# A change to a kernel

A Trainium2 kernel in raw Bass. Each change is traced through the code before it is run; then its result is given, and at the end why.

## The inputs

From the reference program:

~~~python
kernel_name = 'mk_seq_preln_d1_jaxref_r2_b5c8cb'
~~~

The reference program's inputs, by name, type and shape:

~~~text
L0_attn_x: float32 [4, 2048, 512]
L0_attn_conv_w: float32 [512, 1, 4]
L0_attn_conv_b: float32 [512]
L0_attn_Win: float32 [512, 80]
L0_attn_b_in: float32 [80]
L0_attn_Wout: float32 [16, 512]
L0_attn_b_out: float32 [512]
L0_attn_A_log: float32 [16]
L0_ffn_w_router: float32 [512, 64]
L0_ffn_b_router: float32 [64]
L0_ffn_we_gate: float32 [64, 512, 256]
L0_ffn_we_up: float32 [64, 512, 256]
L0_ffn_we_down: float32 [64, 256, 512]
L0_ffn_ws_gate: float32 [512, 256]
L0_ffn_ws_up: float32 [512, 256]
L0_ffn_ws_down: float32 [256, 512]
~~~

## The kernel

This version passes the check below. Parts that the changes do not touch are left out, as marked.

~~~python
from contextlib import ExitStack
import concourse.bass as bass
from concourse import mybir
ALU = mybir.AluOpType
ACT = mybir.ActivationFunctionType
AX = mybir.AxisListType
F32 = mybir.dt.float32
F32R = mybir.dt.float32r
BF16 = mybir.dt.bfloat16
I32 = mybir.dt.int32
U32 = mybir.dt.uint32
P = 128
B, L, D = 4, 2048, 512
T = B * L
DC = D // P
N_STATE, TAPS = 16, 4
PROJ = 3 * N_STATE
E, F, TOPK = 64, 256, 8
FC = F // P
GROUPS, TOP_GROUPS = 8, 4
GSIZE = E // GROUPS
ROUTED_SCALE = 2.5
LN_EPS = 1e-5
A_EPS = 1e-4
ROW = D + E
NB = T // P
TILES = T * TOPK // P + E
TABLE = (TILES // P + 1) * P
SUB = 4
WSLOTS = 4
UNROLL, SHORT = 8, 4
NEG = -3.0e38
class Shared:
    pass
def after(eng, sem, count):
    if not isinstance(count, int) or count > 0:
        eng.wait_ge(sem, count)
# ... lines 38 to 42 left out
def constants(nc, k):
    with ExitStack() as ctx:
        ahead_i = ctx.enter_context(nc.sbuf_tensor("ahead_i", [NB, NB], I32))
        ahead = ctx.enter_context(nc.sbuf_tensor("ahead", [NB, NB], F32))
        left_i = ctx.enter_context(nc.sbuf_tensor("left_i", [NB, P], I32))
        row_i = ctx.enter_context(nc.sbuf_tensor("row_i", [P, TABLE], I32))
        rank_i = ctx.enter_context(nc.sbuf_tensor("rank_i", [P, TABLE], I32))
        slot_i = ctx.enter_context(nc.sbuf_tensor("slot_i", [NB, P], I32))
        block_i = ctx.enter_context(nc.sbuf_tensor("block_i", [NB, 1], I32))
        block_f = ctx.enter_context(nc.sbuf_tensor("block_f", [NB, 1], F32))
        in_group = ctx.enter_context(nc.sbuf_tensor("in_group", [NB, 1], F32))
        is_first = ctx.enter_context(nc.sbuf_tensor("is_first", [NB, 1], F32))
        step = ctx.enter_context(nc.sbuf_tensor("step", [NB, 1], F32))
        made = ctx.enter_context(nc.semaphore("consts_made"))
        cleared = ctx.enter_context(nc.semaphore("consts_cleared"))
        dve_made = ctx.enter_context(nc.semaphore("consts_dve_made"))
        R = B * N_STATE
        block = ctx.enter_context(nc.Block())
        @block.gpsimd
        def _(pool):
            nc.gpsimd.memset(k.bias_raw[:], 0.0).then_inc(cleared, 1)
            nc.gpsimd.memset(k.ident[:], 0.0).then_inc(cleared, 1)
            nc.gpsimd.memset(k.tri[:], 1.0).then_inc(cleared, 1)
            nc.gpsimd.memset(k.neg_tri[:], -1.0).then_inc(cleared, 1)
            nc.gpsimd.memset(k.nhalf[:], -0.5)
            nc.gpsimd.memset(k.euler[:], 2.718281828459045)
            nc.gpsimd.iota(ahead_i[:], [[1, NB]], base=0, channel_multiplier=-1).then_inc(made, 1)
            nc.gpsimd.iota(left_i[:], [[0, P]], base=NB, channel_multiplier=-1).then_inc(made, 1)
            nc.gpsimd.iota(slot_i[:], [[1, P]], base=0, channel_multiplier=0).then_inc(made, 1)
            nc.gpsimd.iota(block_i[:], [[0, 1]], base=0, channel_multiplier=1).then_inc(made, 1)
            nc.gpsimd.iota(row_i[:], [[1, TABLE]], base=0, channel_multiplier=0).then_inc(made, 1)
            nc.gpsimd.iota(rank_i[:], [[P, TABLE]], base=0, channel_multiplier=1).then_inc(made, 1)
            nc.gpsimd.iota(k.tile_i[:], [[P, TILES // P + 1]], base=0, channel_multiplier=1).then_inc(made, 1)
            pool.wait_ge(cleared, 4)
            nc.gpsimd.affine_select(out=k.ident[:], in_=k.ident[:], compare_op=ALU.not_equal, fill=1.0,
                                    base=0, pattern=[[-1, P]], channel_multiplier=1).then_inc(made, 1)
            for tri in (k.tri, k.neg_tri):
                nc.gpsimd.affine_select(out=tri[:], in_=tri[:], compare_op=ALU.is_ge, fill=0.0,
                                        base=0, pattern=[[1, P]], channel_multiplier=-1).then_inc(made, 1)
        @block.vector
        def _(dve):
            nc.vector.memset(k.zeros[:], 0.0).then_inc(dve_made, 1)
            nc.vector.memset(k.wout_raw[:], 0.0).then_inc(dve_made, 1)
            nc.vector.memset(k.last_weight[:], 1.0)
            dve.wait_ge(made, 7)
            nc.vector.tensor_scalar(ahead[:], ahead_i[:], 0.0, None, ALU.max)
            nc.vector.tensor_copy(k.left[:], left_i[:])
            nc.vector.tensor_copy(k.slot_row[:], slot_i[:])
            nc.vector.tensor_copy(k.tile_row[:], row_i[:])
            nc.vector.tensor_copy(k.rank_row[:], rank_i[:])
            nc.vector.tensor_copy(k.tile_f[:], k.tile_i[:])
            nc.vector.tensor_copy(block_f[:], block_i[:])
            dve.drain()
            nc.vector.tensor_scalar(k.last_weight[:, P - 1:P], k.rank_row[:, 0:1], 1.0, None, ALU.add)
            nc.vector.tensor_copy(k.ahead[:], ahead[:])
            nc.vector.tensor_scalar(k.is_ahead[:], ahead[:], 1.0, None, ALU.min)
            nc.vector.tensor_scalar(block_i[:], block_i[:], SUB - 1, None, ALU.bitwise_and)
            nc.vector.tensor_scalar(is_first[:], block_f[:], 0.0, float((SUB - 1) * L - P), ALU.is_equal, ALU.mult)
            dve.drain()
            nc.vector.tensor_copy(in_group[:], block_i[:])
            dve.drain()
            nc.vector.tensor_scalar(step[:], in_group[:], 0.0, float(P - SUB * L), ALU.is_equal, ALU.mult)
            dve.drain()
            nc.vector.scalar_tensor_tensor(out=step[:], in0=step[:], scalar=float(L), in1=is_first[:], op0=ALU.add,
                                           op1=ALU.add)
            dve.drain()
            nc.vector.tensor_copy(k.ranks[:, :, P + 1], step[:].to_broadcast([NB, E]))
        @block.sync
        def _(sp):
            sp.wait_ge(dve_made, 1)
            sp.dma_start(k.router_bias[:], k.b_router.partition_broadcast(P)).then_inc(k.wout_loaded, 16)
            sp.dma_start(k.rows[T:T + P, :], k.zeros[:]).then_inc(k.zeros_stored, 16)
            sp.dma_start(k.out[T:T + P, :], k.zeros[:, 0:D]).then_inc(k.zeros_stored, 16)
def ssm_inputs(nc, k):
    QT = 4
    QL = L // QT
    HB = 64
    with ExitStack() as ctx:
        def sb(name, shape, dt=F32):
            return ctx.enter_context(nc.sbuf_tensor(name, shape, dt))
        def ps(name, shape, dt=F32):
            return ctx.enter_context(nc.psum_tensor(name, shape, dt))
        def sem(name):
            return ctx.enter_context(nc.semaphore("a_" + name))
# ... lines 127 to 168 left out
        NT = L // P
        H = L // 2
# ... lines 171 to 211 left out
        def _(pool):
            with pool.Fori(0, B * QT // 2) as n:
                for half in range(2):
                    pool.wait_ge(var_ready, 2 * n + half + 1)
                    nc.gpsimd.tensor_tensor(rstd[:, half], var_eps[:], k.nhalf[:], ALU.pow).then_inc(rstd_ready, 1)
# ... lines 217 to 333 left out
        def _(act):
# ... lines 335 to 340 left out
            act.dma_start(b_pair[N_STATE:PROJ, :], k.b_in[N_STATE:5 * N_STATE].rearrange("(n j) -> n j", j=2)) \
                .then_inc(w_loaded, 16)
            for j, w in enumerate((k.ws_gate, k.ws_up)):
                act.dma_start(k.w_gu[:, j, :, :], w.rearrange("(p c) f -> p c f", c=DC)).then_inc(k.shared_loaded, 16)
            act.dma_start(k.w_down[:], k.ws_down.rearrange("(p c) d -> p c d", c=FC)).then_inc(k.shared_loaded, 16)
# ... lines 346 to 405 left out
def scan_states(nc, k):
    R = B * N_STATE
    H = L // 2
    with ExitStack() as ctx:
        def sb(name, shape, dt=F32):
            return ctx.enter_context(nc.sbuf_tensor("s_" + name, shape, dt))
        def sem(name):
            return ctx.enter_context(nc.semaphore("s_" + name))
# ... lines 414 to 449 left out
        def _(sp):
            for at in range(0, P, N_STATE):
                sp.dma_start(a_log[at:at + N_STATE, :], k.A_log.unsqueeze(1)).then_inc(a_loaded, 16)
            def load(j, half, sem):
                rows = k.proj[half, j].rearrange("b n l -> (b n) l")
                for late in range(2):
                    sp.dma_start(part[R * late:R * late + R, j - 1, half, :],
                                 rows[:, H * late:H * late + H]).then_inc(sem, 16)
            sp.wait_ge(k.last_stored, 16 * 4)
            for j in (1, 2):
                for half in range(2):
                    load(j, half, loaded_bc)
            sp.wait_ge(k.zeros_stored, 32)
        @block.gpsimd
        def _(pool):
            nc.gpsimd.memset(half_col[:], 0.5)
            nc.gpsimd.memset(minus_one[:], -1.0)
            pool.wait_ge(a_loaded, P)
            nc.gpsimd.tensor_tensor(e_a[:], k.euler[:], a_log[:], ALU.pow).then_inc(exp_ready, 1)
            pool.drain()
            nc.gpsimd.memset(k.states[R:P, 1, :].bitcast(F32), 1.0)
            pool.drain()
            pool.wait_ge(w_high_ready, 2)
            nc.gpsimd.tensor_tensor(k.wout_low[0:R], k.wout_raw[0:R], k.wout_high[0:R].bitcast(F32), ALU.subtract)
            pool.drain()
            nc.gpsimd.tensor_tensor(k.wout_low[R + 32:P], k.bias_raw[R + 32:P], k.wout_low[R + 32:P].bitcast(F32),
                                    ALU.subtract)
            pool.drain()
            pool.wait_ge(loaded_bc, 16 * 8)
            for x in range(2):
                nc.gpsimd.tensor_tensor(part[:, x, 0, :], part[:, x, 0, :], part[:, x, 1, :],
                                        ALU.add).then_inc(bc_ready, 1)
        @block.scalar
        def _(act):
            act.wait_ge(delta_ready, 1)
            nc.scalar.activation(t0[:], delta[:], ACT.Abs)
            act.drain()
            nc.scalar.activation(t1[:], t0[:], ACT.Sigmoid).then_inc(act_step, 1)
            act.drain()
            nc.scalar.activation(t2[:], t1[:], ACT.Ln).then_inc(log_ready, 1)
            act.drain()
            nc.scalar.activation(t3[:], t2[:], ACT.Sigmoid).then_inc(log_ready, 1)
            act.wait_ge(k.wout_loaded, 16 * (4 * B + 1))
            nc.scalar.copy(k.wout_high[:], k.wout_raw[:]).then_inc(w_high_ready, 1)
            nc.scalar.copy(k.wout_low[R:P], k.bias_raw[R:P]).then_inc(w_high_ready, 1)
            act.wait_ge(softplus_ready, 1)
            act.wait_ge(small_ready, 2)
            nc.scalar.activation(t1[:], t0[:], ACT.Sigmoid, scale=neg_e_a[:]).then_inc(act_step, 1)
            nc.scalar.activation(t2[:], t0[:], ACT.Identity, scale=sixth[:], bias=half_col[:]).then_inc(affine_ready, 1)
            act.drain()
            nc.scalar.activation(t4[:], t1[:], ACT.Identity, scale=2.0, bias=minus_one[:]).then_inc(affine_ready, 1)
            act.wait_ge(product_ready, 1)
            nc.scalar.activation(t2[:], t2[:], ACT.Identity, scale=is_small[:], bias=is_small[:]).then_inc(affine_ready, 1)
            for late in range(2):
                act.wait_ge(states_made, late + 1)
                for copy in range(2):
                    nc.scalar.copy(k.states[0:R, copy, H * late:H * late + H],
                                   t3[0:R, :] if late == 0 else t0[0:R, :]).then_inc(high_ready, 1)
# ... lines 508 to 514 left out
            nc.vector.tensor_tensor(k.w_down_low[:], k.w_down[:], k.w_down_high[:].bitcast(F32), ALU.subtract)
            v.wait_ge(exp_ready, 1)
            nc.vector.tensor_scalar(is_big[:], e_a[:], A_EPS, None, ALU.is_ge)
            nc.vector.tensor_scalar(is_small[:], e_a[:], A_EPS, None, ALU.is_lt)
            nc.vector.tensor_scalar(neg_e_a[:], e_a[:], -1.0, None, ALU.mult).then_inc(small_ready, 1)
            nc.vector.tensor_scalar(neg_small[:], e_a[:], A_EPS, -1.0, ALU.min, ALU.mult)
            v.drain()
            nc.vector.tensor_tensor(a_safe[:], e_a[:], is_small[:], ALU.max)
            nc.vector.tensor_scalar(sixth[:], neg_small[:], 1.0 / 6.0, None, ALU.mult).then_inc(small_ready, 1)
            v.drain()
            nc.vector.reciprocal(scale_big[:], a_safe[:])
            v.drain()
            nc.vector.tensor_scalar(scale_big[:], scale_big[:], is_big[:], -1.0, ALU.mult, ALU.mult)
            v.wait_ge(log_ready, 2)
            nc.vector.reciprocal(t4[:], t3[:])
            v.drain()
            nc.vector.scalar_tensor_tensor(out=t4[:], in0=t4[:], scalar=-1.0, in1=t1[:], op0=ALU.add, op1=ALU.mult)
            v.drain()
            nc.vector.scalar_tensor_tensor(out=t4[:], in0=t4[:], scalar=-1.0, in1=t2[:], op0=ALU.add, op1=ALU.add)
            v.drain()
            nc.vector.scalar_tensor_tensor(out=t0[:], in0=delta[:], scalar=0.0, in1=t4[:], op0=ALU.max,
                                           op1=ALU.subtract).then_inc(softplus_ready, 1)
            v.drain()
            v.wait_ge(act_step, 2)
            nc.vector.tensor_scalar(t3[:], t1[:], -1.0, 1.0, ALU.mult, ALU.add)
            v.drain()
            nc.vector.reciprocal(t3[:], t3[:])
            v.wait_ge(affine_ready, 1)
            nc.vector.scalar_tensor_tensor(out=t2[:], in0=t2[:], scalar=neg_small[:], in1=t0[:], op0=ALU.mult,
                                           op1=ALU.mult).then_inc(product_ready, 1)
            v.drain()
            v.wait_ge(affine_ready, 2)
            nc.vector.tensor_tensor(t1[:], t1[:], t3[:], ALU.mult)
            nc.vector.scalar_tensor_tensor(out=t4[:], in0=t4[:], scalar=scale_big[:], in1=t3[:], op0=ALU.mult,
                                           op1=ALU.mult)
            v.drain()
            v.wait_ge(affine_ready, 3)
            nc.vector.tensor_tensor(t4[:], t4[:], t2[:], ALU.add)
            v.drain()
            v.wait_ge(bc_ready, 2)
            nc.vector.tensor_tensor(t4[:], t4[:], bm, ALU.mult)
            v.drain()
            nc.vector.tensor_tensor_scan(t2[0:R, :], t1[0:R, :], t4[0:R, :], 0.0, ALU.mult, ALU.add)
            v.drain()
            nc.vector.tensor_copy(carry[R:P, :], t2[0:R, H - 1:H])
            nc.vector.tensor_tensor(t3[0:R, :], cm[0:R], t2[0:R, :], ALU.mult).then_inc(states_made, 1)
            v.drain()
            nc.vector.tensor_tensor_scan(t2[R:P, :], t1[R:P, :], t4[R:P, :], carry[R:P, :], ALU.mult, ALU.add)
            v.drain()
            nc.vector.tensor_tensor(t0[0:R, :], cm[R:P], t2[R:P, :], ALU.mult).then_inc(states_made, 1)
            v.drain()
            for late in range(2):
                cols = slice(H * late, H * late + H)
                v.wait_ge(high_ready, 2 * late + 1)
                nc.vector.tensor_tensor(k.states[R:P, 0, cols], t3[0:R, :] if late == 0 else t0[0:R, :],
                                        k.states[0:R, 0, cols].bitcast(F32), ALU.subtract)
def token_tiles(nc, k):
    G = L // P
    with ExitStack() as ctx:
        def sb(name, shape, dt=F32):
            return ctx.enter_context(nc.sbuf_tensor("t_" + name, shape, dt))
        def ps(name, shape, dt=F32):
            return ctx.enter_context(nc.psum_tensor("t_" + name, shape, dt))
        def sem(name):
            return ctx.enter_context(nc.semaphore("t_" + name))
        x_in = sb("x_in", [P, SUB, D])
        chs = sb("chs", [P, 2, 2, P], F32R)
        x1 = sb("x1", [P, 2, SUB, D])
        stats = sb("stats", [P, SUB, 6])
        moments = sb("moments", [P, SUB, 2])
        var_eps = sb("var_eps", [P, SUB])
        rstd = sb("rstd", [P, SUB])
        shift = sb("shift", [P, SUB])
        xn = sb("xn", [P, 2, SUB, D])
        xT = sb("xT", [P, 2, DC, P])
        xT_high = sb("xT_high", [P, 2, DC, P], F32R)
        xT_low = sb("xT_low", [P, 2, DC, P], F32R)
        sig = sb("sig", [P, 2, F])
        silu = sb("silu", [P, 2, F])
        h = sb("h", [P, 2, F])
        hT_high = sb("hT_high", [P, 2, FC, P], F32R)
        hT_low = sb("hT_low", [P, 2, FC, P], F32R)
        y_out = sb("y_out", [P, SUB, D])
        scores = sb("scores", [P, 2, SUB, E])
        biased = sb("biased", [P, SUB, E])
        hi4 = sb("hi4", [P, SUB, GROUPS, 4])
        lo4 = sb("lo4", [P, SUB, GROUPS, 4])
        hi2 = sb("hi2", [P, SUB, GROUPS, 2])
        mid2 = sb("mid2", [P, SUB, GROUPS, 2])
        lo2 = sb("lo2", [P, SUB, GROUPS, 2])
        hi1 = sb("hi1", [P, SUB, GROUPS])
        mid1 = sb("mid1", [P, SUB, GROUPS])
        lo1 = sb("lo1", [P, SUB, GROUPS])
        gscore = sb("gscore", [P, SUB, GROUPS])
        gsorted = sb("gsorted", [P, SUB, GROUPS])
        g_above = sb("g_above", [P, SUB, GROUPS])
        g_tied = sb("g_tied", [P, SUB, GROUPS])
        n_above = sb("n_above", [P, SUB])
        ones8 = sb("ones8", [P, GROUPS])
        g_rank = sb("g_rank", [P, SUB, GROUPS])
        g_open = sb("g_open", [P, SUB, GROUPS])
        masked = sb("masked", [P, SUB, E])
        top = sb("top", [P, SUB, TOPK])
        struck = sb("struck", [P, SUB, E])
        chosen = sb("chosen", [P, 2, SUB, E], BF16)
        picked = sb("picked", [P, SUB, E])
        partial = sb("partial", [P, SUB, E // 2])
        total = sb("total", [P, SUB])
        inverse = sb("inverse", [P, SUB])
        weights = sb("weights", [P, SUB, E])
        counts = sb("counts", [E, 2, SUB, P], BF16)
        ps_y = ps("ps_y", [P, D])
        ps_x = ps("ps_x", [P, DC, P])
        ps_r = ps("ps_r", [P, SUB, E])
        ps_h = ps("ps_h", [P, FC, P])
        ps_gu = [ps(f"ps_gu{i}", [P, 2, F]) for i in range(2)]
        ps_o = ps("ps_o", [P, D])
        ps_count = ps("ps_count", [E, SUB, P])
        first_y = (ps_y[:], ps_o[:], ps_gu[0][:].rearrange("p j f -> p (j f)"), ps_gu[1][:].rearrange("p j f -> p (j f)"))
        x_loaded = [sem(f"x_loaded{i}") for i in range(SUB)]
        chs_ready = sem("chs_ready")
        y_done = sem("y_done")
        x1_made = sem("x1_made")
        var_ready = sem("var_ready")
        rstd_ready = sem("rstd_ready")
        shift_ready = sem("shift_ready")
        normed = sem("normed")
        xn_stored = [sem(f"xn_stored{i}") for i in range(2)]
        xt_done = sem("xt_done")
        xT_ready = sem("xT_ready")
        xT_high_ready = sem("xT_high_ready")
        xT_low_ready = sem("xT_low_ready")
        r_done = sem("r_done")
        scored = sem("scored")
        gu_done = sem("gu_done")
        sig_ready = sem("sig_ready")
        h_made = sem("h_made")
        ht_done = sem("ht_done")
        hT_high_ready = sem("hT_high_ready")
        hT_low_ready = sem("hT_low_ready")
        o_done = sem("o_done")
        out_made = sem("out_made")
        out_stored = [sem(f"out_stored{i}") for i in range(SUB)]
        chosen_ready = sem("chosen_ready")
        weights_ready = sem("weights_ready")
        weights_stored = sem("weights_stored")
        counted = sem("counted")
        counts_kept = sem("counts_kept")
        counts_stored = [sem(f"counts_stored{i}") for i in range(2)]
        ranks_loaded = sem("ranks_loaded")
        block = ctx.enter_context(nc.Block())
        rows = k.rows[0:T, :].rearrange("(b j p) d -> b j p d", j=G, p=P)
        out = k.out[0:T, :].rearrange("(b j p) d -> b j p d", j=G, p=P)
        def walk(eng, step):
            def pair(n, first, last):
                for half in range(2):
                    g = 2 * n + half
                    behind = half if first else 2
                    ahead = 1 - half if last else 2
                    for s in range(SUB):
                        step(g, half, s, behind, ahead)
            pair(0, True, False)
            pair(1, False, False)
            with eng.Fori(2, G // 2 - 1) as n:
                pair(n, False, False)
            pair(G // 2 - 1, False, True)
        @block.sync
        def _(sp):
            def load_x(g, s):
                sp.wait_ge(x1_made, SUB * g + s + 1)
                sp.dma_start(x_in[:, s, :], k.x_blocks[s, g]).then_inc(x_loaded[s], 16)
            def store_xn(g, half, s):
                sp.wait_ge(normed, SUB * g + s + 1)
                sp.dma_start(rows[s, g, :, 0:D], xn[:, half, s, :]).then_inc(xn_stored[half], 16)
            def store_weights(g):
                sp.wait_ge(weights_ready, g + 1)
                for s in range(SUB):
                    sp.dma_start(rows[s, g, :, D:ROW], weights[:, s, :]).then_inc(weights_stored, 16)
            def store_counts(g, half):
                sp.wait_ge(counts_kept, g + 1)
                sp.dma_start(k.counts[bass.ds(SUB * g, SUB)].rearrange("s e t -> e s t"), counts[:, half]) \
                    .then_inc(counts_stored[half], 16)
            def load_ranks(at, to):
                sp.dma_start(k.ranks[at:to, :, 0:P], k.counts[at:to]).then_inc(ranks_loaded, 16)
            def store_out(g, s):
                sp.wait_ge(out_made, SUB * g + s + 2)
                sp.dma_start(out[s, g], y_out[:, s, :]).then_inc(out_stored[s], 16)
            def step(g, half, s, behind, ahead):
                if ahead >= 2:
                    load_x(g + 2, s)
                if ahead >= 1 and s >= 2:
                    for t in (2 * s - 4, 2 * s - 3):
                        store_xn(g + 1, 1 - half, t)
                if s >= 2:
                    store_out(g, s - 2)
                elif behind >= 1:
                    store_out(g - 1, s + 2)
                if s == 0 and behind >= 2:
                    store_weights(g - 2)
                if s == 2 and behind >= 2:
                    store_counts(g - 2, half)
            for g in range(2):
                for s in range(SUB):
                    load_x(g, s)
            for s in range(SUB):
                store_xn(0, 0, s)
            walk(sp, step)
            for s in (SUB - 2, SUB - 1):
                store_out(G - 1, s)
            for half in range(2):
                sp.wait_ge(counts_stored[half], 16 * (G // 2 - 1))
            load_ranks(0, SUB * (G - 2))
            for half, g in enumerate((G - 2, G - 1)):
                store_counts(g, half)
            for half in range(2):
                sp.wait_ge(counts_stored[half], 16 * G // 2)
            load_ranks(SUB * (G - 2), NB)
            for g in (G - 2, G - 1):
                store_weights(g)
            for s in range(SUB):
                sp.wait_ge(out_stored[s], 16 * G)
            for half in range(2):
                sp.wait_ge(xn_stored[half], 16 * SUB * G // 2)
            sp.wait_ge(weights_stored, 16 * SUB * G)
            sp.wait_ge(ranks_loaded, 32)
        @block.gpsimd
        def _(pool):
            def deviation(g):
                pool.wait_ge(var_ready, g + 1)
                after(pool, normed, SUB * g)
                nc.gpsimd.tensor_tensor(rstd[:], var_eps[:], k.nhalf[:], ALU.pow).then_inc(rstd_ready, 1)
            def weigh(g, half):
                pool.wait_ge(chosen_ready, g + 1)
                after(pool, weights_ready, g)
                nc.gpsimd.tensor_tensor(picked[:], scores[:, half], chosen[:, half], ALU.mult)
                pool.drain()
                nc.gpsimd.tensor_tensor(partial[:], picked[:, :, 0:E // 2], picked[:, :, E // 2:E], ALU.add)
                pool.drain()
                width = E // 4
                while width >= 1:
                    nc.gpsimd.tensor_tensor(partial[:, :, 0:width], partial[:, :, 0:width],
                                            partial[:, :, width:2 * width], ALU.add)
                    pool.drain()
                    width //= 2
                nc.gpsimd.tensor_scalar(total[:], partial[:, :, 0], 1e-20, 1.0 / ROUTED_SCALE, ALU.add, ALU.mult)
                pool.drain()
                nc.gpsimd.tensor_tensor(total[:], total[:], inverse[:], ALU.pow)
                pool.drain()
                after(pool, weights_stored, 16 * SUB * g)
                nc.gpsimd.tensor_tensor(weights[:], picked[:], total[:].unsqueeze(2).to_broadcast([P, SUB, E]),
                                        ALU.mult).then_inc(weights_ready, 1)
            def step(g, half, s, behind, ahead):
                if s == 1 and ahead >= 1:
                    deviation(g + 1)
                if s == SUB - 1 and behind >= 1:
                    weigh(g - 1, 1 - half)
            nc.gpsimd.memset(inverse[:], -1.0)
            pool.drain()
            deviation(0)
            walk(pool, step)
            weigh(G - 1, 1)
        @block.tensor
        def _(pe):
            pe.sem_inc(xt_done, 2 * SUB)
            pe.sem_inc(gu_done, 2)
            pe.sem_inc(ht_done, 2)
            pe.sem_inc(o_done, 2)
            def ssm_out(g, half, s):
                if s == 0:
                    pe.wait_ge(chs_ready, g + 1)
                if isinstance(g, int) and g == 0:
                    bank = first_y[s]
                else:
                    bank = ps_y
                    pe.wait_ge(x1_made, SUB * g + s + SUB)
                nc.tensor.matmul(bank[:], chs[:, half, 0, :], k.wout_high[:, s, :], start=True,
                                 stop=False)
                nc.tensor.matmul(bank[:], chs[:, half, 1, :], k.wout_low[:, s, :], start=False,
                                 stop=True).then_inc(y_done, 1)
            def turn_x(g, half, s):
                i = SUB * g + s
                pe.wait_ge(normed, i + 1)
                pe.wait_ge(xT_low_ready, i + 1)
                chunks = xn[:, half, s, :].rearrange("p (q c) -> p c q", c=DC)
                for c in range(DC):
                    last = nc.tensor.transpose(ps_x[:, c, :], chunks[:, c, :], k.ident[:])
                last.then_inc(xt_done, 1)
            def gate_up(g, s, turned):
                i = SUB * g + s
                pe.wait_ge(xT_high_ready, i + 2)
                pe.wait_ge(h_made, i + 1)
                for j, (x, w) in enumerate(((xT_high, k.w_gu_high), (xT_high, k.w_gu_low), (xT_low, k.w_gu_high))):
                    if x is xT_low:
                        if turned:
                            turn_h(*turned)
                        pe.wait_ge(xT_low_ready, i + 2)
                    for c in range(DC):
                        last = nc.tensor.matmul(ps_gu[s % 2][:], x[:, s % 2, c, :], w[:, :, c, :],
                                                start=(j == 0 and c == 0), stop=(j == 2 and c == DC - 1))
                last.then_inc(gu_done, 1)
            def route(g, s):
                i = SUB * g + s
                pe.wait_ge(xT_ready, i + 2)
                pe.wait_ge(scored, i + 1)
                for c in range(DC):
                    last = nc.tensor.matmul(ps_r[:, s, :], xT[:, s % 2, c, :],
                                            k.w_r[:, c, :], start=(c == 0), stop=(c == DC - 1))
                last.then_inc(r_done, 1)
            def down(g, s):
                i = SUB * g + s
                pe.wait_ge(hT_high_ready, i + 2)
                pe.wait_ge(out_made, i + 1)
                for j, (x, w) in enumerate(((hT_high, k.w_down_high), (hT_high, k.w_down_low), (hT_low, k.w_down_high))):
                    if x is hT_low:
                        pe.wait_ge(hT_low_ready, i + 2)
# ... lines 830 to 896 left out
            def copy_states(g, half):
                after(act, y_done, SUB * (g - 1))
                nc.scalar.copy(chs[:, half], k.states[:, :, bass.ds(P * g, P)].bitcast(F32)).then_inc(chs_ready, 1)
# ... lines 900 to 966 left out
        def _(v):
# ... lines 968 to 1012 left out
            def finish(g, half, s):
                i = SUB * g + s
                v.wait_ge(o_done, i + 3)
                after(v, out_stored[s], 16 * g)
                nc.vector.tensor_tensor(y_out[:, s, :], x1[:, half, s, :], ps_o[:], ALU.add).then_inc(out_made, 1)
            def group_halves(g, half):
                v.wait_ge(scored, SUB * (g + 1) + SUB)
# ... lines 1020 to 1125 left out
def tile_table(nc, k):
    Q = TILES // P + 1
    with ExitStack() as ctx:
        def sb(name, shape, dt=F32):
            return ctx.enter_context(nc.sbuf_tensor("q_" + name, shape, dt))
# ... lines 1131 to 1136 left out
        this = sb("this", [P, Q])
        before = sb("before", [P, Q])
        expert = sb("expert", [P, Q])
        order = sb("order", [P, Q])
# ... lines 1141 to 1164 left out
        def ps(name, shape):
            return ctx.enter_context(nc.psum_tensor("q_" + name, shape, F32))
# ... lines 1167 to 1172 left out
        made = ctx.enter_context(nc.semaphore("q_made"))
        stored = ctx.enter_context(nc.semaphore("q_stored"))
        pairs_stored = ctx.enter_context(nc.semaphore("q_pairs_stored"))
        totalled = ctx.enter_context(nc.semaphore("q_totalled"))
        upto_made = ctx.enter_context(nc.semaphore("q_upto_made"))
        upto_turned = ctx.enter_context(nc.semaphore("q_upto_turned"))
        of_tile_made = ctx.enter_context(nc.semaphore("q_of_tile_made"))
        begins_made = ctx.enter_context(nc.semaphore("q_begins_made"))
        spread_out = ctx.enter_context(nc.semaphore("q_spread_out"))
        block = ctx.enter_context(nc.Block())
        @block.vector
        def _(v):
# ... lines 1185 to 1211 left out
            nc.vector.scalar_tensor_tensor(out=of_tile[:], in0=this_row[:], scalar=ends[:], in1=of_tile[:],
                                           op0=ALU.is_lt, op1=ALU.mult).then_inc(of_tile_made, 1)
            nc.vector.tensor_copy(begins_row[:], begins[:].to_broadcast([E, P])).then_inc(begins_made, 1)
            v.wait_ge(totalled, 3)
            nc.vector.tensor_scalar(base[:], ps_base[:], begins[:], None, ALU.add).then_inc(begins_made, 1)
            nc.vector.tensor_copy(k.ranks[:, :, P], ps_step[:])
            v.drain()
            for q in range(Q):
                for j, (tile, what, of) in enumerate(((this, expert, ones), (this, order, used),
                                                      (before, order_before, used), (this, first, tiles))):
                    nc.vector.scalar_tensor_tensor(out=scrap[:, 4 * q + j, :], in0=upto[:], scalar=tile[:, q:q + 1],
                                                   in1=of[:], op0=ALU.is_le, op1=ALU.mult, accum_out=what[:, q:q + 1])
            nc.vector.tensor_tensor(order_of[:], order_of[:], used[:], ALU.subtract)
            v.drain()
            nc.vector.tensor_scalar(two_before[:], order[:], -2.0, None, ALU.add)
            nc.vector.tensor_scalar(reused[:], order[:], 2.0, None, ALU.is_ge)
            v.drain()
            for q in range(Q):
                nc.vector.scalar_tensor_tensor(out=scrap[:, 4 * Q + q, :], in0=order_of[:],
                                               scalar=two_before[:, q:q + 1], in1=tiles[:], op0=ALU.is_lt,
                                               op1=ALU.mult, accum_out=freed[:, q:q + 1])
            nc.vector.tensor_copy(order_i[:], order[:])
            nc.vector.tensor_tensor(order_before[:], order_before[:], order[:], ALU.not_equal)
            nc.vector.tensor_scalar(before[:], k.tile_f[:], 0.0, None, ALU.is_equal)
            v.drain()
            nc.vector.tensor_tensor(first[:], first[:], k.tile_f[:], ALU.subtract)
            nc.vector.tensor_scalar(place_i[:], order_i[:], WSLOTS - 1, None, ALU.bitwise_and)
            nc.vector.tensor_tensor(new[:], order_before[:], before[:], ALU.max)
            v.drain()
            nc.vector.tensor_tensor(first[:], first[:], alive[:], ALU.mult)
            nc.vector.tensor_copy(place[:], place_i[:])
            nc.vector.scalar_tensor_tensor(out=new[:], in0=expert[:], scalar=2.0, in1=new[:], op0=ALU.mult, op1=ALU.add)
            v.drain()
            nc.vector.scalar_tensor_tensor(out=table[:, :, 0], in0=new[:], scalar=float(WSLOTS), in1=place[:],
                                           op0=ALU.mult, op1=ALU.add)
            nc.vector.scalar_tensor_tensor(out=table[:, :, 1], in0=first[:], scalar=1.0, in1=k.tile_f[:],
                                           op0=ALU.add, op1=ALU.add)
            nc.vector.tensor_copy(pairs[:, :, 0], place[:])
            nc.vector.tensor_copy(pairs[:, :, 1], expert[:])
            nc.vector.scalar_tensor_tensor(out=table[:, :, 2], in0=freed[:], scalar=1.0, in1=reused[:],
                                           op0=ALU.add, op1=ALU.add)
            v.drain().then_inc(made, 1)
            for i, (at, to) in enumerate(((0, 512), (512, TABLE))):
                v.wait_ge(spread_out, 2 * i + 2)
                nc.vector.scalar_tensor_tensor(out=k.begin[:, at:to], in0=k.tile_row[0:NB, at:to], scalar=float(-P),
                                               in1=ps_begin[i][:, 0:to - at], op0=ALU.mult, op1=ALU.add)
                nc.vector.tensor_tensor(k.rank[:, at:to], k.rank_row[:, at:to], ps_first[i][:, 0:to - at], ALU.subtract)
            by_eight = pairs_row[:].rearrange("o (m s) f -> o m s f", s=UNROLL)
            by_four = pairs_row[:].rearrange("o (m s) f -> o m s f", s=SHORT)
            packed_eight = k.packed[:].rearrange("o (m s) -> o m s", s=UNROLL)
            packed_four = k.packed[:].rearrange("o (m s) -> o m s", s=SHORT)
            v.wait_ge(pairs_stored, 32)
            for t in range(UNROLL - 2, 0, -1):
                nc.vector.scalar_tensor_tensor(
                    out=places[:], in0=by_eight[:, :, UNROLL - 1, 0] if t == UNROLL - 2 else places[:],
                    scalar=float(WSLOTS), in1=by_eight[:, :, t, 0], op0=ALU.mult, op1=ALU.add)
                if t >= SHORT:
                    nc.vector.scalar_tensor_tensor(
                        out=experts[:], in0=by_four[:, :, SHORT - 1, 1] if t == UNROLL - 2 else experts[:],
                        scalar=float(E), in1=by_four[:, :, t - SHORT, 1], op0=ALU.mult, op1=ALU.add)
                v.drain()
            nc.vector.scalar_tensor_tensor(out=packed_eight[:, :, 0], in0=places[:], scalar=float(WSLOTS),
                                           in1=by_eight[:, :, 0, 0], op0=ALU.mult, op1=ALU.add)
            nc.vector.tensor_copy(packed_four[:, :, 1], experts[:])
        @block.tensor
        def _(pe):
            totals = k.ranks[:, :, P - 1]
            nc.tensor.matmul(ps_total[:], k.left[:], totals, start=True, stop=True).then_inc(totalled, 1)
            nc.tensor.matmul(ps_base[:], totals, k.ahead[:], start=True, stop=True).then_inc(totalled, 1)
            nc.tensor.matmul(ps_step[:], k.is_ahead[:], totals, start=True, stop=True).then_inc(totalled, 1)
            pe.wait_ge(upto_made, 1)
            nc.tensor.transpose(ps_turned[:, 0, :], upto[:], k.ident[:])
            nc.tensor.transpose(ps_turned[:, 1, :], tiles[:], k.ident[:]).then_inc(upto_turned, 1)
            pe.wait_ge(of_tile_made, 1)
            pe.wait_ge(begins_made, 2)
            for i, (at, to) in enumerate(((0, 512), (512, TABLE))):
                nc.tensor.matmul(ps_begin[i][:, 0:to - at], base[:], of_tile[:, at:to], start=True,
                                 stop=True).then_inc(spread_out, 1)
                nc.tensor.matmul(ps_first[i][:, 0:to - at], begins_row[:], of_tile[:, at:to], start=True,
                                 stop=True).then_inc(spread_out, 1)
        @block.sync
        def _(sp):
            sp.wait_ge(made, 1)
            sp.dma_start(k.pairs.rearrange("(q p) f -> p q f", p=P), pairs[:]).then_inc(pairs_stored, 16)
            sp.dma_start(k.table.rearrange("(q p) f -> p q f", p=P), table[:]).then_inc(stored, 16)
            sp.wait_ge(pairs_stored, 16)
            sp.dma_start(pairs_row[:], k.pairs.unsqueeze(0)).then_inc(pairs_stored, 16)
            sp.wait_ge(stored, 16)
            sp.dma_start(k.tiles[:], k.table.rearrange("t f -> (t f)").unsqueeze(0)).then_inc(stored, 16)
            sp.wait_ge(stored, 32)
def expert_tiles(nc, k):
    XS, YS = 8, 8
    AHEAD_FIND, AHEAD_IDS, AHEAD_X = 12, 7, 5
    AHEAD_W, WS = 6, 4
    RETIRE = 3
    with ExitStack() as ctx:
        def sb(name, shape, dt=F32):
            return ctx.enter_context(nc.sbuf_tensor("e_" + name, shape, dt))
        def ps(name, shape, dt=F32):
            return ctx.enter_context(nc.psum_tensor("e_" + name, shape, dt))
        def sem(name):
            return ctx.enter_context(nc.semaphore("e_" + name))
        W = 2 * DC * F + FC * D
        DOWN = 2 * DC * F
        w_raw = sb("w_raw", [P, 2, W])
        w_high = sb("w_high", [P, WSLOTS, W], F32R)
        w_low = sb("w_low", [P, WSLOTS, W], F32R)
        x_ids = sb("x_ids", [P, UNROLL], U32)
        y_ids = sb("y_ids", [P, UNROLL], U32)
        x = sb("x", [P, XS, ROW])
        weight = sb("weight", [P, UNROLL])
        xT_high = sb("xT_high", [P, 2, DC, P], F32R)
        xT_low = sb("xT_low", [P, 2, DC, P], F32R)
        silu = sb("silu", [P, 2, F])
        h = sb("h", [P, 2, F])
        hT_high = sb("hT_high", [P, 2, FC, P], F32R)
        hT_low = sb("hT_low", [P, 2, FC, P], F32R)
        y = sb("y", [P, YS, D])
        past = sb("past", [NB, SHORT, P], BF16)
        rest = sb("rest", [P, SHORT])
        below = sb("below", [P, 2, P])
        tokens = sb("tokens", [P, SHORT])
        tile_ids = sb("tile_ids", [P, TABLE])
        ps_x = ps("ps_x", [P, DC, P])
        ps_gu = [ps(f"ps_gu{i}", [P, 2, F]) for i in range(2)]
        ps_h = ps("ps_h", [P, FC, P])
        ps_find = [ps(f"ps_find{i}", [P, 2, P + 2]) for i in range(2)]
        ps_y = [ps(f"ps_y{i}", [P, D]) for i in range(2)]
        w_loaded = [sem(f"w_loaded{i}") for i in range(WS)]
        marked = sem("marked")
        found = sem("found")
        picked = sem("picked")
        ids_ready = sem("ids_ready")
        gathered = [sem(f"gathered{i}") for i in range(XS)]
        added = [sem(f"added{i}") for i in range(YS)]
        retired = sem("retired")
        pool_begun = sem("pool_begun")
        sp_begun = sem("sp_begun")
        act_begun = sem("act_begun")
        dve_begun = sem("dve_begun")
        xt_done = sem("xt_done")
        PARTS = (slice(0, DOWN), slice(DOWN, W))
        w_high_ready = [sem(f"w_high_ready{part}") for part in range(2)]
        w_low_ready = [sem(f"w_low_ready{part}") for part in range(2)]
        xT_high_ready = sem("xT_high_ready")
        xT_low_ready = sem("xT_low_ready")
        weight_ready = sem("weight_ready")
        gu_done = sem("gu_done")
        silu_ready = sem("silu_ready")
        h_made = sem("h_made")
        ht_done = sem("ht_done")
        hT_high_ready = sem("hT_high_ready")
        hT_low_ready = sem("hT_low_ready")
        y_done = sem("y_done")
        y_made = sem("y_made")
        block = ctx.enter_context(nc.Block())
        def walk(eng, step):
            for s in range(UNROLL):
                step(s, s)
            with eng.Fori(1, TILES // UNROLL - 1) as n:
                for s in range(UNROLL):
                    step(UNROLL * n + s, s)
            for s in range(UNROLL):
                step(TILES - UNROLL + s, s)
        def short_walk(eng, step):
# ... lines 1377 to 1386 left out
        def exists(i):
            return not isinstance(i, int) or 0 <= i < TILES
        def entry(eng, i, field, most):
            return eng.value_load(k.tiles[0:1, bass.ds(3 * i + field, 1)], min_val=min(field, 1),
                                  max_val=most)
        class Words:
            def __init__(self, eng):
                self.eng, self.held = eng, [None] * UNROLL
# ... lines 1395 to 1398 left out
            def place(self, s):
                return self.held[s][0]
            def is_new(self, s):
                return (self.held[s][1] & WSLOTS) > 0
            def expert(self, s):
                return self.held[s][1] // (2 * WSLOTS)
# ... lines 1405 to 1409 left out
        def _(sp):
            words = Words(sp)
            def load_weights(i, s):
                words.load(i, s)
                e = sp.snap(words.expert(s), min_val=0, max_val=E - 1)
                half = sp.snap(words.place(s) & 1)
                after(sp, w_high_ready[0], i - WS + 1)
                sp.wait_ge(w_low_ready[1], entry(sp, i, 2, TILES + 2))
                sp.sem_inc(sp_begun, 1)
                for at, w in ((0, k.we_gate), (DC * F, k.we_up), (DOWN, k.we_down)):
                    sp.dma_start(w_raw[:, bass.ds(half, 1), at:at + DC * F],
                                 w[bass.ds(e, 1)].rearrange("o (p c) f -> p o (c f)", p=P),
                                 cond=words.is_new(s)).then_inc(w_loaded[s % WS], 16)
            def retire(i, s):
                sp.wait_ge(added[s % YS], 16 // YS * (i - s % YS) + 16)
                sp.sem_inc(retired, 1)
            def step(i, s):
                if exists(i - RETIRE):
                    retire(i - RETIRE, (s - RETIRE) % UNROLL)
                if exists(i + AHEAD_W):
                    load_weights(i + AHEAD_W, (s + AHEAD_W) % UNROLL)
            sp.sem_inc(retired, 1)
            for i in range(AHEAD_W):
                load_weights(i, i)
            walk(sp, step)
            for i in range(RETIRE, 0, -1):
                retire(TILES - i, UNROLL - i)
        @block.gpsimd
        def _(pool):
            def gather(i, s):
                pool.wait_ge(ids_ready, i + 1)
                after(pool, xt_done, i - XS + 1)
                after(pool, weight_ready, i - XS + 1)
                pool.sem_inc(pool_begun, 1)
                pool.indirect_dma_start(x[:, s % XS, :], None, k.rows, bass.IndirectOffsetOnAxis(x_ids[:, s:s + 1], 0)) \
                    .then_inc(gathered[s % XS], 16)
            def add(i, s):
                first = entry(pool, i, 1, TILES)
                pool.wait_ge(y_made, i + 1)
                pool.wait_ge(retired, first)
                pool.sem_inc(pool_begun, 1)
                pool.indirect_dma_start(k.out, bass.IndirectOffsetOnAxis(y_ids[:, s:s + 1], 0), y[:, s % YS, :], None,
                                        compute_op=ALU.add).then_inc(added[s % YS], 16)
            def step(i, s):
                if exists(i + AHEAD_X):
                    gather(i + AHEAD_X, (s + AHEAD_X) % UNROLL)
                if exists(i - 2):
                    add(i - 2, (s - 2) % UNROLL)
            for i in range(AHEAD_X):
                gather(i, i)
            walk(pool, step)
            for i in (2, 1):
                add(TILES - i, UNROLL - i)
            for j in range(YS):
                pool.wait_ge(added[j], 16 * TILES // YS)
        @block.tensor
        def _(pe):
# ... lines 1467 to 1470 left out
            def read(word, i):
                pe.reg_load(word, k.packed[0:1, bass.ds(i, 1)])
            def place_of(s):
                word = pe.snap(places[0 if s >= 0 else 1], min_val=0, max_val=WSLOTS ** UNROLL - 1)
                return pe.snap((word // WSLOTS ** (s % UNROLL)) & (WSLOTS - 1))
# ... lines 1476 to 1482 left out
            def expert_of(t):
                word = pe.snap(experts, min_val=0, max_val=E ** SHORT - 1)
                return pe.snap((word // E ** t) & (E - 1), min_val=0, max_val=E - 1)
            def find(i, experts):
                pe.wait_ge(marked, i + SHORT)
                after(pe, picked, i)
                for t, e in enumerate(experts):
                    last = nc.tensor.matmul(ps_find[t // 2][:, t % 2, :], past[:, t, :],
                                            k.ranks[:, bass.ds(e, 1), :].rearrange("j o t -> j (o t)"), start=True,
# ... lines 1492 to 1599 left out
            def take_ids(i, column):
                act.wait_ge(picked, i + 1)
                nc.scalar.copy(x_ids[:, bass.ds(column, 1)], tile_ids[:, bass.ds(i, 1)]).then_inc(ids_ready, 1)
# ... lines 1603 to 1697 left out
            words.load(0, 0)
            split_low(0, 0, 0)
            keep_low(0, 0)
            short_walk(v, step)
            keep_h_low(TILES - 1, SHORT - 1)
            for i in (2, 1):
                scale(TILES - i, SHORT - i, UNROLL - i)
def program(nc, x, conv_w, conv_b, Win, b_in, Wout, b_out, A_log, w_router, b_router,
            we_gate, we_up, we_down, ws_gate, ws_up, ws_down, out):
    with ExitStack() as ctx:
        def sb(name, shape, dt=F32):
            return ctx.enter_context(nc.sbuf_tensor(name, shape, dt))
        k = Shared()
        k.x_blocks = x.rearrange("b (j p) d -> b j p d", p=P)
        k.conv_w = conv_w
        k.conv_b = conv_b
        k.Win = Win
        k.b_in = b_in
        k.Wout = Wout
        k.b_out = b_out
        k.A_log = A_log
        k.w_router = w_router
        k.b_router = b_router
        k.we_gate = we_gate
        k.we_up = we_up
        k.we_down = we_down
        k.ws_gate = ws_gate
        k.ws_up = ws_up
        k.ws_down = ws_down
        k.out = out
        k.proj = nc.dram_tensor("ssm_proj", [2, PROJ // N_STATE, B, N_STATE, L], F32).ap()
        k.rows = nc.dram_tensor("token_rows", [T + P, ROW], F32).ap()
        k.counts = nc.dram_tensor("rank_counts", [NB, E, P], BF16).ap()
        k.pairs = nc.dram_tensor("tile_pairs", [(TILES // P + 1) * P, 2], F32).ap()
        k.table = nc.dram_tensor("tile_table", [(TILES // P + 1) * P, 3], I32).ap()
        k.ident = sb("ident", [P, P])
        k.slot_row = sb("slot_row", [NB, P])
        k.last_weight = sb("last_weight", [P, P])
        k.ranks = sb("ranks", [NB, E, P + 2], BF16)
        k.begin = sb("begin", [NB, TABLE])
        k.rank = sb("rank", [P, TABLE])
        k.tiles = sb("tiles", [1, TABLE * 3], I32)
        k.packed = sb("packed", [1, TABLE], I32)
        with ExitStack() as early:
            def sb(name, shape, dt=F32):
                return early.enter_context(nc.sbuf_tensor(name, shape, dt))
            k.tri = sb("tri", [P, P], BF16)
            k.neg_tri = sb("neg_tri", [P, P], BF16)
            k.ahead = sb("ahead_bf", [NB, NB], BF16)
            k.is_ahead = sb("is_ahead", [NB, NB], BF16)
            k.left = sb("left", [NB, P], BF16)
            k.nhalf = sb("nhalf", [P, SUB])
            k.euler = sb("euler", [P, 1])
            k.tile_i = sb("tile_i", [P, TILES // P + 1], I32)
            k.tile_f = sb("tile_f", [P, TILES // P + 1])
            k.tile_row = sb("tile_row", [P, TABLE])
            k.rank_row = sb("rank_row", [P, TABLE])
            k.router_bias = sb("router_bias", [P, E])
            k.shared_rows = sb("shared_rows", [P, DC * (L + 2)], F32R)
            k.states = k.shared_rows[:, 0:2 * L].rearrange("p (c l) -> p c l", c=2)
            k.wout_high, k.wout_low = (k.shared_rows[:, at:at + B * D].rearrange("p (b d) -> p b d", b=B)
                                       for at in (2 * L, 2 * L + B * D))
            k.w_gu_high = sb("w_gu_high", [P, 2, DC, F], F32R)
            k.w_gu_low = sb("w_gu_low", [P, 2, DC, F], F32R)
            k.w_down_high = sb("w_down_high", [P, FC, D], F32R)
            k.w_down_low = sb("w_down_low", [P, FC, D], F32R)
            k.w_r = sb("w_r", [P, DC, E])
            k.wout_loaded = early.enter_context(nc.semaphore("wout_loaded"))
            k.shared_loaded = early.enter_context(nc.semaphore("shared_loaded"))
            k.delta_loaded = early.enter_context(nc.semaphore("delta_loaded"))
            k.last_stored = early.enter_context(nc.semaphore("last_stored"))
            k.delta_parts = k.w_gu_low[:].bitcast(F32).rearrange("p j c f -> p (j c f)").rearrange("p (h l) -> p h l", h=2)
            k.zeros_stored = early.enter_context(nc.semaphore("zeros_stored"))
            with ExitStack() as raw:
                k.zeros, k.wout_raw, k.bias_raw, k.w_gu, k.w_down = (
                    raw.enter_context(nc.sbuf_tensor(name, shape, F32)) for name, shape in
                    (("zeros", [P, ROW]), ("wout_raw", [P, B, D]), ("bias_raw", [P, B, D]),
                     ("w_gu", [P, 2, DC, F]), ("w_down", [P, FC, D])))
                k.proj_rows = raw.enter_context(nc.sbuf_tensor("proj_rows", [P, L + 1], F32))
                constants(nc, k)
                ssm_inputs(nc, k)
                scan_states(nc, k)
            token_tiles(nc, k)
            tile_table(nc, k)
        expert_tiles(nc, k)
_INS = ["L0_attn_x", "L0_attn_conv_w", "L0_attn_conv_b", "L0_attn_Win", "L0_attn_b_in", "L0_attn_Wout", "L0_attn_b_out",
        "L0_attn_A_log", "L0_ffn_w_router", "L0_ffn_b_router", "L0_ffn_we_gate", "L0_ffn_we_up", "L0_ffn_we_down",
        "L0_ffn_ws_gate", "L0_ffn_ws_up", "L0_ffn_ws_down"]
def kernel(**inputs):
    import numpy as np
    import concourse.bacc as bacc
    from concourse.bass_utils import run_bass_kernel_spmd
    nc = bacc.Bacc("TRN2", target_bir_lowering=False, num_devices=1)
    arrays, args = {}, []
    for name in _INS:
        a = np.ascontiguousarray(inputs[name])
        arrays["in_" + name] = a
        args.append(nc.dram_tensor("in_" + name, a.shape, mybir.dt.from_np(a.dtype), kind="ExternalInput").ap())
    args.append(nc.dram_tensor("out_0", (T + P, D), F32, kind="ExternalOutput").ap())
    program(nc, *args)
    result = run_bass_kernel_spmd(nc, [arrays], core_ids=[0])
    return result.results[0]["out_0"][:T].reshape(B, L, D)
~~~

## The check

Each version is built for the chip and then run in the instruction-level simulator with its race detector on. The run must end, and the outputs must be finite and agree with the reference within bounds. A version can fail by a data race, a semaphore race, a deadlock, NaN or inf, wrong values, a read of memory that it has not written, or a refusal by the build. The simulator fills memory that was never written with NaN and refuses most reads of bytes that still belong to an earlier tile.

## Change 1, to the kernel above

~~~diff
--- before.py
+++ after.py
@@ -594,7 +594,7 @@
         h = sb("h", [P, 2, F])
         hT_high = sb("hT_high", [P, 2, FC, P], F32R)
         hT_low = sb("hT_low", [P, 2, FC, P], F32R)
-        y_out = sb("y_out", [P, SUB, D])
+        y_out = k.y_out
         scores = sb("scores", [P, 2, SUB, E])
         biased = sb("biased", [P, SUB, E])
         hi4 = sb("hi4", [P, SUB, GROUPS, 4])
@@ -621,7 +621,7 @@
         partial = sb("partial", [P, SUB, E // 2])
         total = sb("total", [P, SUB])
         inverse = sb("inverse", [P, SUB])
-        weights = sb("weights", [P, SUB, E])
+        weights = k.weights
         counts = sb("counts", [E, 2, SUB, P], BF16)
         ps_y = ps("ps_y", [P, D])
         ps_x = ps("ps_x", [P, DC, P])
@@ -654,10 +654,10 @@
         hT_low_ready = sem("hT_low_ready")
         o_done = sem("o_done")
         out_made = sem("out_made")
-        out_stored = [sem(f"out_stored{i}") for i in range(SUB)]
+        out_stored = k.out_stored
         chosen_ready = sem("chosen_ready")
         weights_ready = sem("weights_ready")
-        weights_stored = sem("weights_stored")
+        weights_stored = k.weights_stored
         counted = sem("counted")
         counts_kept = sem("counts_kept")
         counts_stored = [sem(f"counts_stored{i}") for i in range(2)]
@@ -719,23 +719,20 @@
             for s in range(SUB):
                 store_xn(0, 0, s)
             walk(sp, step)
-            for s in (SUB - 2, SUB - 1):
-                store_out(G - 1, s)
+            store_out(G - 1, SUB - 2)
+            store_weights(G - 2)
             for half in range(2):
                 sp.wait_ge(counts_stored[half], 16 * (G // 2 - 1))
             load_ranks(0, SUB * (G - 2))
-            for half, g in enumerate((G - 2, G - 1)):
-                store_counts(g, half)
+            store_counts(G - 2, 0)
+            store_out(G - 1, SUB - 1)
+            store_counts(G - 1, 1)
             for half in range(2):
                 sp.wait_ge(counts_stored[half], 16 * G // 2)
             load_ranks(SUB * (G - 2), NB)
-            for g in (G - 2, G - 1):
-                store_weights(g)
-            for s in range(SUB):
-                sp.wait_ge(out_stored[s], 16 * G)
+            store_weights(G - 1)
             for half in range(2):
                 sp.wait_ge(xn_stored[half], 16 * SUB * G // 2)
-            sp.wait_ge(weights_stored, 16 * SUB * G)
             sp.wait_ge(ranks_loaded, 32)
         @block.gpsimd
         def _(pool):
@@ -1291,6 +1288,9 @@
                                  stop=True).then_inc(spread_out, 1)
         @block.sync
         def _(sp):
+            for stored in k.out_stored:
+                sp.wait_ge(stored, 16 * (L // P))
+            sp.wait_ge(k.weights_stored, 16 * SUB * (L // P))
             sp.wait_ge(made, 1)
             sp.dma_start(k.pairs.rearrange("(q p) f -> p q f", p=P), pairs[:]).then_inc(pairs_stored, 16)
             sp.dma_start(k.table.rearrange("(q p) f -> p q f", p=P), table[:]).then_inc(stored, 16)
@@ -1777,6 +1777,10 @@
                 constants(nc, k)
                 ssm_inputs(nc, k)
                 scan_states(nc, k)
+            k.out_stored = [early.enter_context(nc.semaphore(f"out_stored{i}")) for i in range(SUB)]
+            k.weights_stored = early.enter_context(nc.semaphore("weights_stored"))
+            k.y_out = sb("y_out", [P, SUB, D])
+            k.weights = sb("weights", [P, SUB, E])
             token_tiles(nc, k)
             tile_table(nc, k)
         expert_tiles(nc, k)
~~~

### Trace

1. The diff, hunk by hunk.
   - `token_tiles`: `y_out = k.y_out`, fp32 [128, 4, 512], 8192 bytes per partition.
   - `weights = k.weights`, fp32 [128, 4, 64], 1024 bytes per partition.
   - `out_stored = k.out_stored` (four semaphores) and `weights_stored = k.weights_stored`.
   - Tail of the sync block: the last `store_out`, `store_weights` and `store_counts` calls are reordered. The waits `out_stored[s] >= 16 * G` and `weights_stored >= 16 * SUB * G` are removed.
   - `tile_table` sync block: three lines are put in front, `for stored in k.out_stored: sp.wait_ge(stored, 16 * (L // P))` and a wait on `k.weights_stored`.
   - `program`: the five semaphores and two tensors are entered on `early`, after `raw` closes.

2. Allocation. Is `sb` in `program` the right one? Inside `with ExitStack() as early` the name is rebound to a function that enters on `early`, and the new lines follow that rebinding. The buffers therefore outlive `token_tiles` and `tile_table` and end before `expert_tiles`. During `token_tiles` the bytes only move; during `tile_table` 9216 bytes more are live, after far larger `t_` buffers such as `x1` and `xn` (16 KiB each) have gone. Space closes.

3. Who writes the moved buffers before their stores? `finish` writes `y_out[:, s, :]` and increments `out_made`; `weigh` writes `weights[:]` and increments `weights_ready`. Both go through the aliases, so first write and first read keep their order: `store_out` waits `out_made >= SUB * g + s + 2`, and `store_weights` waits `weights_ready >= g + 1`.

4. Tail of the sync block, with G = 16. The walk at g = 15, s = 0 issues `store_weights(13)`, at s = 2 `store_counts(13, 1)`, and at s = 3 `store_out(15, 1)`. The new tail issues `store_out(15, 2)` at `out_made >= 64`, then `store_weights(14)` at `weights_ready >= 15`.
   Can the latter block? `weigh(14)` runs in the pool's step g = 15, s = 3 and needs `weights_stored >= 16 * 4 * 14 = 896`, met by stores 0 to 13, already issued. It also needs `chosen_ready >= 15`, whose producer is in left-out lines; no printed line makes it depend on the sync tail. `weigh(15)` needs 960, which `store_weights(14)` supplies, now earlier.

5. Counts. `counts_stored[half] >= 16 * 7 = 112` is met by g = 0 to 13, seven per half. Then come `load_ranks(0, 56)`, `store_counts(14, 0)`, `store_out(15, 3)` at `out_made >= 65`, and `store_counts(15, 1)`. `finish(15, 3)` waits `out_stored[3] >= 240`, met by `store_out(14, 3)` issued at g = 15, s = 1. No printed wait in `token_tiles` needs 256. The body of `keep_counts` is left out, so nothing is claimed of it. `load_ranks(56, 64)` still follows `counts_stored[half] >= 128`. No cycle appears.

6. The removed waits. Does anything overwrite the stores' sources while they are in flight? `y_out` and `weights` stay allocated through `tile_table`. The new lines wait `out_stored[s] >= 16 * 16 = 256` and `weights_stored >= 16 * 4 * 16 = 1024`; totals are 16 stores per `s` and 64 weight stores, so both are reachable. The gathers of `k.rows` and accumulates into `k.out` come in the later `expert_tiles` block. That intent holds.

7. Neighbours of the added lines in `tile_table`'s sync function. The enclosing function has `stored = ctx.enter_context(nc.semaphore("q_stored"))`. The added loop is `for stored in k.out_stored:` inside the nested `def _(sp)`. Does that name clash? In Python an assignment by a `for` target makes the name local to the whole function. After the loop, `stored` is `k.out_stored[3]`, and `q_stored` is no longer used in this function.

8. Following that name with values:
   - After the loop `out_stored[3]` holds 256.
   - `sp.dma_start(k.table..., table[:]).then_inc(stored, 16)` increments `out_stored[3]` towards 272.
   - `sp.wait_ge(pairs_stored, 16)` waits for the pairs store only.
   - `sp.wait_ge(stored, 16)` tests 256 against 16 and passes at once, where it should have waited for the table store.
   - `sp.dma_start(k.tiles[:], k.table...)` reads `k.table` in DRAM.
   - `sp.wait_ge(stored, 32)` also passes at once.

9. Does anything else order the table store before the load of `k.tiles`? Both are issued from the same engine, but the Trainium skill's DMA page says two DMAs on one engine or queue are not ordered, and that a dependent DMA needs a wait on the first one's full completion semaphore. `pairs_stored >= 16` belongs to a different transfer. The vector block's `pairs_stored >= 32` does not concern the table either. So the write and the read of `k.table` are unordered on every schedule: a DRAM race, even where the data happens to land in time.

10. A second consequence: the load into `k.tiles` has no effective completion wait before the block ends. In `expert_tiles`, `entry` does `eng.value_load(k.tiles[0:1, ...])` on several engines, for instance in `load_weights` through `entry(sp, i, 2, TILES + 2)`. That read is not ordered after the DMA's write of `k.tiles`. Stale or never-written entries could then be taken as thresholds or words, but this follows the race on `k.table`.

11. Other ways to fail. `q_stored` being unused is harmless in itself. The waits on `out_stored[3]` at 16 and 32 were already passed by increments that the wait at 256 covers, so no ambiguous wait comes before the memory conflict. The two unwaited increments in flight when `early` releases `out_stored[3]` are a later hazard. Operands are unchanged in engine and memory, so a build refusal has no ground.

12. Weighing. The relocation and reordering trace cleanly. The loop variable shadows the `q_stored` semaphore, which turns both later guards into waits already met. The earliest certain fault is the load of `k.tiles` from `k.table` unordered with the store into `k.table`, followed by the unguarded reads of `k.tiles`. The forecast is a data race; reading unwritten table bytes is the less likely first report.

Verdict before the run: it fails with a data race (chance of passing: 3 in 100).

### Result

The version failed with a data race.

~~~text
RaceCondition: Single-core race (core 0)
READ(tile_table) without proper synchronization with prior op WRITE(tile_table) that updates out_stored3 to 272, but this READ only waited on out_stored3 >= 256. Both are SDMA packets (numbered per (queue, engine) ring, over the whole run, in the order their producers registered them): prior is packets on HWDGE queue of SP (qSPDynamicHW) engines 0,1,2,3,4,5,6,7,8,9,10,11,12,13,14,15 (#382 on engine 0); current is packets on HWDGE queue of SP (qSPDynamicHW) engines 0 (#384 on engine 0): the two DMAs spray these bytes over their engines differently (or the simulator does not know which engine mo [cut]
Prior Instruction I-6264 :  SP DMACopy out=[dt.int32@tile_table_set:[[3, 128], [384, 5], [1, 3]]] in=[dt.int32@q_table_set:[[15, 128], [3, 5], [1, 3]]] queue=qSPDynamicHW mode=Copy oob_is_err=True cce_op=AluOpType.bypass single_packet=False ant_dge_precooked=True  update:S[out_stored3]+=16
Current Instruction I-6268 :  SP DMACopy wait:S[out_stored3]>=16 out=[dt.int32@tiles_set:[[1920, 1], [1, 1920]]] in=[dt.int32@tile_table_set:[[1920, 1], [1, 1920]]] queue=qSPDynamicHW mode=Copy oob_is_err=True cce_op=AluOpType.bypass single_packet=False ant_dge_precooked=True  update:S[out_stored3]+=16
~~~

## Trying a fix

Steps 7 to 9 found this: `stored` means `out_stored3`, so I-6264's table store raises it to 272 while I-6268's printed wait is 16 and the loop already proved 256. The message is cut after its engine remark. Giving the loop its own name restores `q_stored` to both guards.

~~~diff
--- before.py
+++ after.py
@@ -1289,6 +1289,6 @@
         @block.sync
         def _(sp):
-            for stored in k.out_stored:
-                sp.wait_ge(stored, 16 * (L // P))
+            for out_sem in k.out_stored:
+                sp.wait_ge(out_sem, 16 * (L // P))
             sp.wait_ge(k.weights_stored, 16 * SUB * (L // P))
             sp.wait_ge(made, 1)
~~~

With the name free, the table store and the load of `k.tiles` count on `q_stored`, whose waits at 16 and 32 each need the full transfer. The four output waits at 256 and the weights wait at 1024 remain reachable. No space or count changes. The remaining risk is a fault after this point, in the moved buffers or the later accumulation, that the race hid; steps 4 to 6 give no sign of one. Chance of passing: 94 in 100.

The patched version passed the check.

The run confirms that with the loop name freed the moved waits and the reordered tail pass together; no hunk was tested alone, and the patched version was not run on a chip. The patch cures the fault: both table transfers again have their own completion waits. It gives up nothing of the change, whose relocation and later waits stay. The printed lines show no other place to mend.

## Why change 1 failed

Two rules decide the case. A Python `for` target is local to the whole function, which the code's nested `def _(sp)` shows; and by the Trainium skill's DMA page, sharing an engine or a queue does not order a DMA's read after an earlier DMA's write of the same bytes, and only the full completion count shows landed data. The two waits on `q_stored` protected these lines before the change. By that page a chip is open to stale table bytes too (not run).

The trace in hindsight. Steps 7, 8 and 9 decide the case and hold: the name capture, the waits already met and the missing order.

Recounted: `weights_stored` 896 and 1024, `out_made` 64 and 65, `counts_stored` 112 and 128, and 9216 bytes all agree with the code.

Step 10's unguarded reads of `k.tiles` come from the same capture, at `sp.wait_ge(stored, 32)`; the patched version does not have them. Its pass also bears out, for the simulator, what steps 2, 4 and 5 say of space and the reordered tail. Steps 4 and 5 left the producer of `chosen_ready` and the body of `keep_counts` open because those lines are left out.

To carry over. When a change adds a loop or another assignment to a nested function, check whether its target hides a name of the enclosing function that the nested one uses. Where that name is a semaphore, recompute each later wait against the value that the rebound semaphore already holds.
